# A change to a kernel

A Trainium2 kernel in raw Bass. Each change is traced through the code before it is run; then its result is given, and at the end why.

## The inputs

The reference program's inputs, by name, type and shape:

~~~text
x: float32 [6250, 256]
src: int32 [106250]
dst: int32 [106250]
node_type_24: int32 [6250]
L0_gnn_emb: float32 [24, 256]
L0_gnn_le_W1: float32 [1024, 512]
L0_gnn_le_b1: float32 [1024]
L0_gnn_ln_g: float32 [1024]
L0_gnn_ln_b: float32 [1024]
L0_gnn_le_W2: float32 [256, 1024]
L0_gnn_le_b2: float32 [256]
L0_gnn_W1: float32 [256, 256]
L0_gnn_al1: float32 [4, 64]
L0_gnn_ar1: float32 [4, 64]
L0_gnn_b1: float32 [256]
L0_gnn_W2: float32 [256, 256]
L0_gnn_al2: float32 [4, 64]
L0_gnn_ar2: float32 [4, 64]
L0_gnn_b2: float32 [256]
L0_ffn_W_fx: float32 [256, 512]
L0_ffn_b_fx: float32 [512]
L0_ffn_W_x: float32 [256, 512]
L0_ffn_b_x: float32 [512]
L0_ffn_W_slice: float32 [64, 64]
L0_ffn_b_slice: float32 [64]
L0_ffn_W_q: float32 [64, 64]
L0_ffn_W_k: float32 [64, 64]
L0_ffn_W_v: float32 [64, 64]
L0_ffn_W_out: float32 [512, 256]
L0_ffn_b_out: float32 [256]
L0_ffn_temperature: float32 [1, 8, 1, 1]
~~~

## The kernel

This version passes the check below. Parts that the changes do not touch are left out, as marked.

~~~python
from contextlib import ExitStack
import concourse.bass as bass
from concourse import mybir
ALU = mybir.AluOpType
ACT = mybir.ActivationFunctionType
AX = mybir.AxisListType
F32 = mybir.dt.float32
BF16 = mybir.dt.bfloat16
I32 = mybir.dt.int32
DVE_ONLY = (mybir.EngineType.DVE,)
ACT_ONLY = (mybir.EngineType.Activation,)
P = 128
N, E, D = 6250, 106250, 256
HEADS, HID = 4, 64
CLASSES = 24
# ... lines 16 to 22 stand in the diff
NB = ET // TPB
PAIRS = NB // 2
EPP = EP // P
ROW = D + 2 * HEADS
NW = NT * P + P
BIG = 1e30
LN_EPS = 1e-5
SLOPE = 0.2
RING = 4
SH, SD, SG = 8, 64, 64
INNER = SH * SD
RESERVED = 2 * TPB
class Core:
    def __init__(self, nc, ctx, dram):
        self.nc, self.ctx, self.d = nc, ctx, dram
    def sem(self, name):
        return self.ctx.enter_context(self.nc.semaphore(name))
    def sb(self, name, shape, dt=F32):
        return self.ctx.enter_context(self.nc.sbuf_tensor(name, shape, dt))
def sems(nc, ctx, *names):
    return [ctx.enter_context(nc.semaphore(n)) for n in names]
def over_tiles(eng, body):
    body(0, 0)
    with eng.Fori(0, (NT - 1) // 2) as k:
        body(2 * k + 1, 1)
        body(2 * k + 2, 0)
def bcast_rows(ap, parts, n):
    return bass.AP(ap.tensor, ap.offset, [[0, parts], [1, n]])
def constants_and_weights(c):
    nc, d = c.nc, c.d
    with ExitStack() as ctx:
        def sb(name, shape, dt=F32):
            return ctx.enter_context(nc.sbuf_tensor(name, shape, dt))
        emb3 = sb("emb3", [P, 2, 3, 32])
        w1b = sb("w1b", [P, 2, FF])
        b1_bc = sb("b1_bc", [96, FF])
        table = sb("table", [96, FF])
        rest = sb("rest", [96, FF])
        parts = sb("parts", [96, 3, FF], BF16)
        gw = [sb(f"gw{i}", [P, 2, D]) for i in range(2)]
        attn = [sb(f"attn{i}", [P, 2, 2 * HEADS]) for i in range(2)]
        gext1 = sb("gext1", [P, 2, ROW])
        le2 = sb("le2", [P, 2, FF])
        le2_b = sb("le2_b", [P, 2])
        le2_bw = sb("le2_bw", [P, 2, P])
        wxT = sb("wxT", [SD, SH, D])
        wsl = sb("wsl", [SD, SG])
        bx = sb("bx", [SD, SH])
        bx_w = sb("bx_w", [SD, SH, P])
        bsl = sb("bsl", [P, SG])
        temp = sb("temp", [P, SH])
        src_i = sb("src_i", [P, 7, P], I32)
        dst_i = sb("dst_i", [P, 7, P], I32)
        src_f = sb("src_f", [P, 7, P])
        dst_f = sb("dst_f", [P, 7, P])
        rel_f = sb("rel_f", [P, 7, P])
        base_f = sb("base_f", [1, ET])
        ends = sb("ends", [HEADS, 3, ET], I32)
        same = sb("same", [HEADS, 3, ET])
        one_row = sb("one_row", [1, P])
        iota_i = sb("iota_i", [P, P], I32)
        nid_i = sb("nid_i", [P, NT + 1], I32)
        seq = sb("seq", [P, EPP + 1], I32)
        zeros = sb("zeros", [P, 2048])
        pm = [ctx.enter_context(nc.psum_tensor(f"pm{i}", [P, 512], F32)) for i in range(8)]
        (loaded, weights_in, attn_in, pool_done, v_step, p_step, a_step, zeroed) = sems(
            nc, ctx, "loaded", "weights_in", "attn_in", "pool_done", "v_step", "p_step", "a_step", "zeroed")
        n_loaded = [0]
        PE = ["table", "attn1", "attn2", "fused0", "fused1", "fused2", "fused3", "fused4", "fused5", "fused6",
              "fused7", "bias1", "slices0", "slices1", "slice_bias", "base"] + [f"idx{g}" for g in range(7)]
        pe_at = {n: i + 1 for i, n in enumerate(PE)}
        with nc.Block() as block:
            @block.sync
            def _(sp):
# ... lines 97 to 99 left out
                with nc.allow_non_contiguous_dma(reason="short vectors"):
# ... lines 101 to 124 left out
                    load(c.base[:], bass.AP(dst_at.tensor, dst_at.offset + 1, [[0, 1], [P, ET]]))
                    for i, at in enumerate((1, 0, P)):
                        load(ends[:, i, :], bass.AP(dst_at.tensor, dst_at.offset + at, [[0, HEADS], [P, ET]]))
# ... lines 128 to 147 left out
            def _(pool):
# ... lines 149 to 153 left out
                nc.gpsimd.affine_select(out=c.ident[:], in_=c.ident[:], compare_op=ALU.not_equal, fill=1.0, base=0,
                                        pattern=[[-1, P]], channel_multiplier=1).then_inc(pool_done, 1)
                nc.gpsimd.iota(iota_i[:], [[1, P]], base=0, channel_multiplier=0).then_inc(pool_done, 1)
                nc.gpsimd.iota(nid_i[:], [[P, NT + 1]], base=0, channel_multiplier=1).then_inc(pool_done, 1)
            @block.vector
            def _(dve):
# ... lines 160 to 170 left out
                link(V.tensor_copy(c.iota[:], iota_i[:]))
# ... lines 172 to 179 left out
                link(V.tensor_copy(c.to_rows[:, 0:2, :].rearrange("p a (b f) -> p (a b) f", b=2),
                                   c.is_head[:].unsqueeze(2).broadcast_to([P, HEADS, HID])))
                link(V.tensor_copy(c.to_rows[:, 2, 0:HEADS], c.is_head[:]))
                link(V.tensor_copy(c.head_rows[:].rearrange("p (h f) -> p h f", h=HEADS),
                                   c.ident[0:HEADS, 0:HEADS].unsqueeze(2).broadcast_to([HEADS, HEADS, HID])))
                link(V.tensor_copy(c.head_parts[:].rearrange("p (t h) -> p t h", h=HEADS),
                                   c.ident[0:HEADS, 0:HEADS].unsqueeze(1).broadcast_to([HEADS, TPB, HEADS])))
                assert n[0] == 14
                dve.wait_ge(loaded, n_loaded[0])
                link(V.tensor_copy(base_f[:], c.base[:]))
# ... lines 190 to 196 left out
                link(V.tensor_tensor(same[:, 0, :], ends[:, 0, :], ends[:, 1, :], ALU.is_equal))
                link(V.tensor_tensor(same[:, 1, :], ends[:, 0, :], ends[:, 2, :], ALU.is_equal))
                link(V.tensor_tensor(same[:, 2, :], same[:, 0, :], same[:, 1, :], ALU.mult))
                link(V.tensor_scalar(c.go_on[:], same[:, 0, :], -1.0, BIG, ALU.add, ALU.mult))
                link(V.tensor_scalar(c.pass_on[:], same[:, 2, :], -1.0, BIG, ALU.add, ALU.mult))
                link(V.tensor_tensor(c.not_start[:], seq[:, 1:EPP + 1], seq[:, 0:EPP], ALU.is_equal))
                link(V.tensor_copy(le2_bw[:], le2_b[:].unsqueeze(2).broadcast_to([P, 2, P])))
                link(V.tensor_copy(bx_w[:], bx[:].unsqueeze(2).broadcast_to([SD, SH, P])))
# ... lines 205 to 227 left out
                inv = c.inv_temp[:].unsqueeze(2).broadcast_to([P, SH, SG])
                for k in range(2):
                    dve.wait_ge(p_step, pe_at[f"slices{k}"])
                    link(V.tensor_tensor(c.wc[:, k, :].rearrange("p (h g) -> p h g", h=SH),
                                         pm[k][:].rearrange("p (h g) -> p h g", h=SH), inv, ALU.mult))
                dve.wait_ge(p_step, pe_at["slice_bias"])
                cb = c.wc_bias[:].rearrange("p (h g) -> p h g", h=SH)
                link(V.tensor_tensor(cb, pm[7][:].rearrange("p (h g) -> p h g", h=SH),
                                     bsl[:].unsqueeze(1).broadcast_to([P, SH, SG]), ALU.add))
                link(V.tensor_tensor(cb, cb, inv, ALU.mult))
                dve.wait_ge(p_step, pe_at["base"])
                link(V.tensor_copy(c.base_bc[:, 0:512], pm[2][:]))
                link(V.tensor_copy(c.base_bc[:, 512:ET], pm[3][:, 0:ET - 512]))
                for g in range(7):
# ... lines 242 to 245 left out
                    link(V.tensor_copy(c.rel[:, g * P:g * P + rows], q[:, 256:256 + rows]))
# ... lines 247 to 292 left out
def encode(c):
    nc, d = c.nc, c.d
    with ExitStack() as ctx:
        def sb(name, shape, dt=F32):
            return ctx.enter_context(nc.sbuf_tensor(name, shape, dt))
# ... lines 298 to 327 left out
        with nc.Block() as block:
            @block.sync
            def _(sp):
                def store(j, q):
                    sp.wait_ge(fe_ready, j + 1)
                    sp.dma_start(d["table1"][bass.ds(j * P, P), :], fe[q][:]).then_inc(stored[q], 16)
                def load(j, q, n=P):
                    sp.wait_ge(free_x, j + 1)
                    sp.dma_start(x[q][0:n, :], d["x"][bass.ds(j * P, n), :]).then_inc(in_[q], 16)
                    at = d["labels"]
                    sp.dma_start(lab[q][:], at[bass.ds(j * P, P)].unsqueeze(0).broadcast_to([96, P])).then_inc(in_[q], 16)
# ... lines 339 to 376 left out
            def _(dve):
                V = nc.vector
                def norm_x(j, q):
# ... lines 380 to 382 left out
                    V.tensor_scalar(hot[q][:], lab[q][:], c.klass[0:96, :], None, ALU.is_equal).then_inc(hot_ready, 1)
# ... lines 384 to 386 left out
                    V.tensor_scalar(junk[:], c.base_bc[:], c.nid[:, bass.ds(j, 1)], 0.0, ALU.is_lt, ALU.add,
# ... lines 388 to 395 left out
                    V.tensor_scalar(xn[q][:], x[q][:], s[:, 6:7], s[:, 9:10], ALU.subtract,
                                    ALU.mult).then_inc(xn_ready, 1)
                    dve.wait_ge(xn_ready, j + 1)
                    dve.sem_inc(free_x, 1)
                def norm_z(j, q):
# ... lines 401 to 410 left out
                    V.scalar_tensor_tensor(out=s[:, 26:27], in0=s[:, 22:23], scalar=-1.0, in1=s[:, 25:26],
                                           op0=ALU.mult, op1=ALU.mult).then_inc(scale_z, 1)
                    dve.wait_ge(scale_z, j + 1)
                    V.tensor_scalar(zn[q][:, 0:512], p_z[q][:, 0, :], s[:, 25:26], s[:, 26:27], ALU.mult,
                                    ALU.add).then_inc(zn_ready, 1)
                def edge_start(j, q):
# ... lines 417 to 419 left out
                    V.tensor_scalar(junk[:, 0:P], rows[q][:], c.nid[:, bass.ds(j, 1)], 0.0, ALU.is_lt, ALU.add,
                                    accum_out=cnt[q][:]).then_inc(counted, 1)
                    dve.wait_ge(counted, 2 * j + 1)
                    V.scalar_tensor_tensor(out=start_f[q][:], in0=tile_f[q][:], scalar=float(P), in1=cnt[q][:],
                                           op0=ALU.mult, op1=ALU.add).then_inc(counted, 1)
                    dve.wait_ge(counted, 2 * j + 2)
                    V.tensor_copy(start_i[q][:], start_f[q][:]).then_inc(start_ready, 1)
                    V.tensor_copy(c.start[:, bass.ds(j, 1)], start_f[q][:])
# ... lines 428 to 451 left out
            def _(act):
# ... lines 453 to 459 left out
                def mid(j, q):
# ... lines 461 to 464 left out
                    A(zn[q][:, 512:1024], p_z[q][:, 1, :], ACT.Identity, bias=s[:, 26:27],
                      scale=s[:, 25:26]).then_inc(zn_ready, 1)
                def tail(j, q):
                    for h in range(2):
                        act.wait_ge(zT_done, 2 * j + h + 1)
                        for i in range(4):
                            k = 4 * h + i
                            a = A(yT[q][:, k * P:(k + 1) * P], p_zT[:, h, i * P:(i + 1) * P], ACT.Relu,
                                  bias=c.ln_b[:, k:k + 1], scale=c.ln_g[:, k:k + 1])
# ... lines 474 to 506 left out
                            t = T(p_zT[:, h, i * P:(i + 1) * P], zn[q][:, k * P:(k + 1) * P], c.ident[:])
                        t.then_inc(zT_done, 1)
                def fe_mm(j, q):
                    pe.wait_ge(yT_ready, 2 * j + 2)
                    if not (isinstance(j, int) and j == 0):
                        pe.wait_ge(fe_ready, j)
                    for k in range(8):
                        m = M(p_fe[:, 0:ROW], yT[q][:, k * P:(k + 1) * P], c.fused[:, k, :], start=k == 0, stop=k == 7)
                    m.then_inc(fe_done, 1)
                xT(0, 0)
                z(0, 0)
                with pe.Fori(0, (NT - 1) // 2) as k:
                    xT(2 * k + 1, 1)
                    zT(2 * k, 0)
                    z(2 * k + 1, 1)
                    fe_mm(2 * k, 0)
                    xT(2 * k + 2, 0)
                    zT(2 * k + 1, 1)
                    z(2 * k + 2, 0)
                    fe_mm(2 * k + 1, 1)
                zT(NT - 1, 0)
                fe_mm(NT - 1, 0)
def edges(c, layer):
    nc, d = c.nc, c.d
    with ExitStack() as ctx:
        def sb(name, shape, dt=F32):
            return ctx.enter_context(nc.sbuf_tensor(f"{name}_{layer}", shape, dt))
        def two(name, shape, dt=F32):
            return [sb(f"{name}{i}", shape, dt) for i in range(2)]
        rows = two("rows", [P, TPB, ROW])
        scaled = sb("scaled", [P, RING, D])
        window = sb("window", [P, RING, P])
        idx_now = two("idx_now", [P, TPB], I32)
        er = two("er_now", [BP, P])
        el = sb("el", [P, BP])
        dst_i = two("dst_i", [BP, P + 2], I32)
        cut = sb("cut", [BP, P + 1])
        fst = sb("fst", [BP, P])
        e0 = sb("e0", [BP, P])
        e = sb("e", [BP, P])
        run_max = sb("run_max", [BP, P])
        node_max = sb("node_max", [BP, P])
        full_max = sb("full_max", [BP, P])
        down = sb("down", [BP, P])
        prob = sb("prob", [BP, P])
        last_max = sb("last_max", [BP, TPB])
        carried = sb("carried", [HEADS, NB * TPB + 1])
        brought = sb("brought", [HEADS, TPB])
        spread_junk = sb("spread_junk", [BP, TPB])
        carry = sb("carry", [BP, 1])
        fade = sb("fade", [BP, 1])
        fade_t = sb("fade_t", [BP, TPB])
        wt = two("wt", [P, BP])
        fades = two("fades", [P, 3, TPB])
        kept = sb("kept", [P, 2, 3])
        er_at = sb("er_at", [P, EPP, HEADS])
        spread = sb("spread", [P, HEADS, EPP])
        first_id = sb("first_id", [P, 1], I32)
        first_row = sb("first_row", [P, ROW])
        first = sb("first", [P, RING, 3])
        p_part = [ctx.enter_context(nc.psum_tensor(f"p_part{i}_{layer}", [P, 512], F32)) for i in range(RING)]
        p_e = ctx.enter_context(nc.psum_tensor(f"p_e_{layer}", [P, 512], F32))
        p_carry = ctx.enter_context(nc.psum_tensor(f"p_carry_{layer}", [P, 512], F32))
        p_w = ctx.enter_context(nc.psum_tensor(f"p_w_{layer}", [P, 512], F32))
        p_fade = ctx.enter_context(nc.psum_tensor(f"p_fade_{layer}", [P, 512], F32))
        names = ["idx_ready", "el_ready", "eT_done", "link", "last_ready", "last_done", "brought_ready",
                 "brought_done", "down_ready", "carry_ready", "exp_done", "fade_done", "fade_ready", "w_done",
                 "fadeT_done", "w_ready", "scaled_ready", "mm_done", "kept_ready", "taken", "fixed",
                 "copied", "psum_zero"]
        S = dict(zip(names, sems(nc, ctx, *(f"{n}_{layer}" for n in names))))
# ... lines 577 to 582 stand in the diff
            def _(sp):
                def load(b, q):
                    sp.wait_ge(S["down_ready"], b + 1)
                    ee, dd = d[f"er_edge{layer}"], d["dst_seq"]
                    sp.dma_start(er[q][:], ee.rearrange("h (b t e) -> b t h e", t=TPB, e=P)[bass.ds(b, 1)].rearrange(
                        "b t h e -> (b t) h e")).then_inc(loaded[q], 16)
                    sp.dma_start(dst_i[q][:], d["dst_over"][bass.ds(b * TPB, TPB), :].unsqueeze(1).broadcast_to(
                        [TPB, HEADS, P + 2])).then_inc(loaded[q], 16)
                at = d["dst_seq"]
                with nc.allow_non_contiguous_dma(reason="one id per partition"):
                    sp.dma_start(first_id[:], bass.AP(at.tensor, at.offset + 1, [[EPP, P], [1, 1]])).then_inc(moved, 16)
                sp.wait_ge(moved, 16)
                sp.dma_start(er_at[:], d[f"er_start{layer}"].rearrange("(p a) h -> p a h", p=P)).then_inc(moved, 16)
                for h in range(HEADS):
                    sp.wait_ge(scanned, h + 1)
                    sp.dma_start(d[f"er_edge{layer}"][h].rearrange("(p a) -> p a", p=P), spread[:, h, :]).then_inc(moved, 16)
                sp.wait_ge(moved, 16 * (2 + HEADS))
                sp.sem_inc(S["down_ready"], 2)
                with sp.Fori(0, PAIRS) as k:
                    load(2 * k, 0)
                    load(2 * k + 1, 1)
            @block.gpsimd
            def _(pool):
                pool.wait_ge(moved, 16)
                nc.gpsimd.indirect_dma_start(
                    out=first_row[:], out_offset=None, in_=d[f"table{layer}"],
                    in_offset=bass.IndirectOffsetOnAxis(ap=first_id[:], axis=0)).then_inc(row_in, 16)
                with pool.Fori(0, PAIRS) as k:
                    for q in range(2):
                        b = 2 * k + q
                        pool.wait_ge(S["idx_ready"], b + 1)
                        for s in range(TPB):
                            if s % 4 == 0:
                                pool.wait_ge(S["scaled_ready"], b * TPB + s + 4)
                            pool.nop(nofuse=True)
                            nc.gpsimd.indirect_dma_start(
                                out=rows[q][:, s, :], out_offset=None, in_=d[f"table{layer}"],
                                in_offset=bass.IndirectOffsetOnAxis(ap=idx_now[q][:, s:s + 1], axis=0)
                            ).then_inc(gathered[q], 16)
            @block.vector
            def _(dve):
                V = nc.vector
                LINKS = 7
                def index(b, q):
                    V.tensor_copy(idx_now[q][:], c.idx[:, bass.ds(b * TPB, TPB)]).then_inc(S["idx_ready"], 1)
# ... lines 628 to 650 stand in the diff
                    def carries():
                        dve.wait_ge(S["last_done"], b + 1)
# ... lines 653 to 679 stand in the diff
                def take(i, s):
# ... lines 681 to 713 stand in the diff
                index(1, 1)
                dve.wait_ge(moved, 32)
                dve.wait_ge(row_in, 16)
                for h in range(HEADS):
                    V.tensor_tensor_scan(spread[:, h, :], c.not_start[:], er_at[:, :, h],
                                         first_row[:, D + HEADS + h:D + HEADS + h + 1],
                                         ALU.mult, ALU.add).then_inc(scanned, 1)
                if layer == 1:
                    V.memset(c.acc[:], 0.0).then_inc(S["psum_zero"], 1)
                V.memset(carried[:, 0:1], -BIG).then_inc(S["psum_zero"], 1)
                for r in range(RING):
                    V.memset(p_part[r][:], 0.0).then_inc(S["psum_zero"], 1)
                dve.wait_ge(S["psum_zero"], ZEROED)
                dve.sem_inc(S["fixed"], 1)
                for _, step in sorted(prep(0, 0).items()):
                    step()
                with dve.Fori(0, PAIRS - 1) as k:
                    batch(2 * k, 0, True, more=True)
                    batch(2 * k + 1, 1, True, more=True)
                batch(NB - 2, 0, True)
                batch(NB - 1, 1, False)
            @block.scalar
            def _(act):
                A = nc.scalar.activation
                def prep(b, q):
                    def pick():
                        act.wait_ge(gathered[q], (b + 2 - q) * 8 * TPB)
                        A(el[:].rearrange("p (t h) -> p t h", h=HEADS), rows[q][:, :, D:D + HEADS],
                          ACT.Copy).then_inc(S["el_ready"], 1)
                    def probs():
                        act.wait_ge(S["down_ready"], b + 3)
                        A(prob[:], down[:], ACT.Exp).then_inc(S["exp_done"], 1)
                        A(fade[:], full_max[:, 0:1], ACT.Exp, bias=carry[:], scale=-1.0).then_inc(S["fade_done"], 1)
                    def copy_out():
                        act.wait_ge(S["w_done"], b + 1)
                        A(wt[q][:], p_w[:, 0:BP], ACT.Copy).then_inc(S["w_ready"], 1)
# ... lines 750 to 763 stand in the diff
                        A(c.acc[:, :, bass.ds(at[s % 8] + 1, P - 1)],
                          p_part[s % RING][:, 0:3 * P].rearrange("p (a n) -> p a n", a=3)[:, :, 1:P],
                          ACT.Copy).then_inc(S["copied"], 1)
                        if s in steps:
                            steps[s]()
                act.sem_inc(S["copied"], RING)
                for _, step in sorted(prep(0, 0).items()):
                    step()
                with act.Fori(0, PAIRS - 1) as k:
                    batch(2 * k, 0, True)
                    batch(2 * k + 1, 1, True)
                batch(NB - 2, 0, True)
                batch(NB - 1, 1, False)
            @block.tensor
            def _(pe):
                M, T = nc.tensor.matmul, nc.tensor.transpose
                def prep(b, q):
                    def eT():
                        pe.wait_ge(S["el_ready"], b + 1)
                        pe.nop(nofuse=True)
                        T(p_e[0:BP, 0:P], el[:], c.ident[:]).then_inc(S["eT_done"], 1)
                    def last():
                        pe.wait_ge(S["last_ready"], b + 1)
                        pe.nop(nofuse=True)
                        M(p_carry[0:HEADS, 0:TPB], c.is_head[0:BP, :], last_max[:], start=True,
                          stop=True).then_inc(S["last_done"], 1)
                    def bring():
                        pe.wait_ge(S["brought_ready"], b + 1)
                        pe.nop(nofuse=True)
                        M(p_carry[0:BP, 64:64 + TPB], c.head_parts[:], brought[:], start=True,
                          stop=True).then_inc(S["brought_done"], 1)
                    def turn():
                        pe.wait_ge(S["exp_done"], b + 1)
                        pe.nop(nofuse=True)
                        T(p_w[:, 0:BP], prob[:], c.ident[0:BP, 0:BP]).then_inc(S["w_done"], 1)
                    def fades_():
                        pe.wait_ge(S["fade_ready"], b + 1)
                        pe.nop(nofuse=True)
# ... lines 802 to 808 stand in the diff
                        i = b * TPB + s
                        r = s % RING
                        pe.wait_ge(S["scaled_ready"], i + RESERVED + 1)
                        pe.wait_ge(S["copied"], i + 1)
                        for a in range(2):
                            M(p_part[r][:, a * P:(a + 1) * P], scaled[:, r, a * P:(a + 1) * P], window[:, r, :],
                              start=True, stop=True)
                        M(p_part[r][0:HEADS, 2 * P:3 * P], wt[q][:, HEADS * s:HEADS * s + HEADS], window[:, r, :],
                          start=True, stop=True).then_inc(S["mm_done"], 1)
                        if s in steps:
                            steps[s]()
                pe.sem_inc(S["mm_done"], RING)
                pe.sem_inc(S["scaled_ready"], RESERVED)
                pe.wait_ge(S["psum_zero"], ZEROED)
                for _, step in sorted(prep(0, 0).items()):
                    step()
                with pe.Fori(0, PAIRS - 1) as k:
                    batch(2 * k, 0, True)
                    batch(2 * k + 1, 1, True)
                batch(NB - 2, 0, True)
                batch(NB - 1, 1, False)
def end_of_layer(c, ctx, tag, block_bias):
    nc = c.nc
    def sb(name, shape):
        return ctx.enter_context(nc.sbuf_tensor(f"{name}_{tag}", shape, F32))
    flat = sb("flat", [P, NT * HEADS])
    inv_now = [sb(f"inv_now{i}", [HEADS, P]) for i in range(2)]
    avg = [sb(f"avg{i}", [P, 2, P]) for i in range(2)]
    hT = [sb(f"hT{i}", [P, 2, P]) for i in range(2)]
    p_inv = [ctx.enter_context(nc.psum_tensor(f"p_inv{i}_{tag}", [P, 512], F32)) for i in range(2)]
    moved, inv_ready, inv_picked, inv_done, avg_ready, hT_ready = sems(
        nc, ctx, *(f"{n}_{tag}" for n in ("moved", "inv_ready", "inv_picked", "inv_done", "avg_ready", "hT_ready")))
    def move_sums(sp):
        sums = c.acc[0:HEADS, 2, 0:NT * P]
        by_head, by_part = c.d["weight_sums"], c.d["weight_sums"].rearrange("h (a n) -> (h a) n", a=P // HEADS)
        sp.dma_start(by_head, sums).then_inc(moved, 16)
        sp.wait_ge(moved, 16)
        sp.dma_start(flat[:], by_part).then_inc(moved, 16)
        sp.wait_ge(inv_ready, 2)
        sp.dma_start(by_part, flat[:]).then_inc(moved, 16)
        sp.wait_ge(moved, 48)
        sp.dma_start(sums, by_head).then_inc(moved, 16)
    def invert(dve):
        dve.wait_ge(moved, 32)
        nc.vector.tensor_scalar(flat[:], flat[:], 1e-9, None, ALU.max).then_inc(inv_ready, 1)
        dve.wait_ge(inv_ready, 1)
        nc.vector.reciprocal(flat[:], flat[:]).then_inc(inv_ready, 1)
    def pick(act, j, q):
        if isinstance(j, int) and j == 0:
            act.wait_ge(moved, 64)
        nc.scalar.activation(inv_now[q][:], c.acc[0:HEADS, 2, bass.ds(j * P, P)], ACT.Copy).then_inc(inv_picked, 1)
    def spread(pe, j, q):
        pe.wait_ge(inv_picked, j + 1)
        for a in range(2):
            m = nc.tensor.matmul(p_inv[q][:, a * P:(a + 1) * P], c.head_rows[:, a * P:(a + 1) * P],
                                 inv_now[q][:], start=True, stop=True)
        m.then_inc(inv_done, 1)
    def average(dve, j, q):
        dve.wait_ge(inv_done, j + 1)
        nc.vector.tensor_tensor(avg[q][:], c.acc[:, 0:2, bass.ds(j * P, P)],
                                p_inv[q][:, 0:2 * P].rearrange("p (a n) -> p a n", a=2), ALU.mult).then_inc(avg_ready, 1)
    def relu(act, j, q):
        act.wait_ge(avg_ready, j + 1)
        for a in range(2):
            i = nc.scalar.activation(hT[q][:, a, :], avg[q][:, a, :], ACT.Relu,
                                     bias=c.gat_b[:, block_bias, a:a + 1])
        i.then_inc(hT_ready, 1)
    def ends(act):
        pick(act, 0, 0)
        with act.Fori(0, (NT - 1) // 2) as k:
            pick(act, 2 * k + 1, 1)
            relu(act, 2 * k, 0)
            pick(act, 2 * k + 2, 0)
            relu(act, 2 * k + 1, 1)
        relu(act, NT - 1, 0)
    return hT, hT_ready, move_sums, invert, spread, average, ends
def second_features(c):
    nc, d = c.nc, c.d
    with ExitStack() as ctx:
# ... lines 888 to 894 left out
        with nc.Block() as block:
            @block.sync
            def _(sp):
                def store(j, q):
                    sp.wait_ge(fe_ready, j + 1)
                    sp.dma_start(d["table2"][bass.ds(j * P, P), :], fe[q][:]).then_inc(stored[q], 16)
# ... lines 901 to 919 left out
            def _(dve):
                def features(j, q):
# ... lines 922 to 924 left out
                    nc.vector.tensor_copy(start_i[q][:], c.start[:, bass.ds(j, 1)])
# ... lines 926 to 956 left out
def join(c):
    nc, d = c.nc, c.d
    with ExitStack() as ctx:
        def two(name, shape):
            return [ctx.enter_context(nc.sbuf_tensor(f"{name}{i}", shape, F32)) for i in range(2)]
# ... lines 962 to 968 left out
        h_done, x2_ready, stat, var_ready, kept, std_ready = sems(
            nc, ctx, "h_done", "x2_ready", "stat", "jvar_ready", "var_kept", "jstd_ready")
        with nc.Block() as block:
            @block.sync
            def _(sp):
                def load(j, q, n=P):
                    sp.dma_start(x[q][0:n, :], d["x"][bass.ds(j * P, n), :]).then_inc(in_[q], 16)
                def store(j, q):
                    sp.wait_ge(x2_ready, j + 1)
                    sp.dma_start(d["x2"][bass.ds(j * P, P), :], x2[q][:]).then_inc(stored[q], 16)
# ... lines 979 to 992 left out
            def _(dve):
# ... lines 994 to 1001 left out
                def variance(j, q):
# ... lines 1003 to 1009 left out
                    V.tensor_copy(c.mean[:, bass.ds(j, 1)], s[:, 6:7])
                    V.tensor_copy(c.rstd[:, bass.ds(j, 1)], s[:, 7:8]).then_inc(kept, 1)
# ... lines 1012 to 1027 left out
            def _(act):
                ends(act)
                act.wait_ge(kept, NT)
                nc.scalar.activation(c.rstd[:], c.rstd[:], ACT.Sqrt, bias=c.eps[:]).then_inc(std_ready, 1)
            @block.tensor
            def _(pe):
                def turn(j, q):
# ... lines 1035 to 1039 left out
                with pe.Fori(0, (NT - 1) // 2) as k:
                    spread(pe, 2 * k + 1, 1)
                    turn(2 * k, 0)
                    spread(pe, 2 * k + 2, 0)
                    turn(2 * k + 1, 1)
                turn(NT - 1, 0)
def slice_block(c):
    nc, d = c.nc, c.d
    with ExitStack() as ctx:
        def sb(name, shape, dt=F32):
            return ctx.enter_context(nc.sbuf_tensor(name, shape, dt))
# ... lines 1051 to 1062 left out
def slice_weights(c, x2, swT, p_sum, bank):
    nc, d = c.nc, c.d
    with ExitStack() as ctx:
        def two(name, shape):
            return [ctx.enter_context(nc.sbuf_tensor(f"{name}{i}", shape, F32)) for i in range(2)]
# ... lines 1068 to 1082 left out
        def wide(v):
            return v.unsqueeze(2).broadcast_to([P, SH, SG])
        with nc.Block() as block:
            @block.sync
            def _(sp):
                def load(j, q):
                    if not (isinstance(j, int) and j < 2):
                        sp.wait_ge(in_[q], (j - q) * 8)
                    sp.dma_start(x2[:, bass.ds(j, 1), :].rearrange("p a n -> p (a n)"),
                                 d["x2"][bass.ds(j * P, P), :]).then_inc(in_[q], 16)
# ... lines 1093 to 1101 left out
            def _(dve):
                V = nc.vector
                def norm(j, r):
                    q = r % 2
                    dve.wait_ge(in_[q], (j - q) * 8 + 16)
                    V.tensor_scalar(xn[r][:, 0:D], x2[:, bass.ds(j, 1), :].rearrange("p a n -> p (a n)"),
                                    c.mean[:, bass.ds(j, 1)], c.rstd[:, bass.ds(j, 1)], ALU.subtract,
                                    ALU.mult).then_inc(xn_ready, 1)
# ... lines 1110 to 1143 left out
            def _(pool):
# ... lines 1145 to 1147 left out
                def weigh(j, q):
                    pool.wait_ge(inv_ready, j + 1)
                    nc.gpsimd.tensor_tensor(sw[q][:].rearrange("p (h g) -> p h g", h=SH), ex[q][:], wide(inv[q][:]),
                                            ALU.mult).then_inc(sw_ready, 1)
# ... lines 1152 to 1162 left out
            def _(act):
# ... lines 1164 to 1170 left out
                def keep(j, q):
                    act.wait_ge(t_done, j + 1)
                    A(swT[:, :, bass.ds(j * P, P)], p_t[:].rearrange("p (k n) -> p k n", k=4),
                      ACT.Copy).then_inc(swT_ready, 1)
                def tile(j, q, ahead=4):
                    if ahead > 3:
                        copy_x(j + 3, 1 - q)
                    keep(j, q)
# ... lines 1179 to 1190 left out
            def _(pe):
# ... lines 1192 to 1199 left out
                def logits(j, q):
                    pe.wait_ge(xT_ready, j + 1)
                    if not (isinstance(j, int) and j < 2):
                        pe.wait_ge(logit_ready, j - 1)
                    for k in range(2):
                        m = M(p_l[q][:], xnT[q][:, k, :], c.wc[:, k, :], start=k == 0, stop=k == 1)
                    m.then_inc(l_done, 1)
                def slices(j, r, first=False, last=False):
                    pe.wait_ge(sw_ready, j + 1)
                    q = r % 2
                    n = TAIL if last else P
                    for s in range(4):
                        M(p_sum[s][:, 0:D + 1], sw[q][0:n, s * P:(s + 1) * P], xn[r][0:n, :], start=first, stop=last)
                    if not first:
# ... lines 1214 to 1217 left out
                def tile(j, r, ahead=4):
                    if ahead > 2:
                        logits(j + 2, r % 2)
                    if ahead > 3:
                        turn_x(j + 3, (r + 3) % 4)
                    slices(j, r, first=isinstance(j, int) and j == 0, last=ahead == 1)
# ... lines 1224 to 1226 left out
                logits(0, 0)
                turn_x(2, 2)
                logits(1, 1)
# ... lines 1230 to 1236 left out
def slice_attention(c, vp, p_sum, bank):
    nc, d = c.nc, c.d
    with ExitStack() as ctx:
        def sb(name, shape, dt=F32):
            return ctx.enter_context(nc.sbuf_tensor(name, shape, dt))
# ... lines 1242 to 1256 left out
        PE = ["meanT", "tokT", "qT", "kT", "v", "lg", "prT", "oT", "vp"]
# ... lines 1258 to 1263 left out
        with nc.Block() as block:
            @block.sync
            def _(sp):
                for k in range(2):
                    sp.dma_start(wfx[:, k, :], d["W_fx"][k * P:(k + 1) * P, :]).then_inc(loaded, 16)
                sp.dma_start(bfx[:], d["b_fx"].unsqueeze(0)).then_inc(loaded, 16)
# ... lines 1270 to 1273 left out
            def _(dve):
# ... lines 1275 to 1282 left out
                for s in range(4):
                    i = V.tensor_scalar(mean[:, s, :], p_sum[s][:, 0:D + 1], inv[:, s, :], None, ALU.mult)
# ... lines 1285 to 1294 left out
                step("low", V.tensor_tensor(heads(lg), bank[3][0:SD, :].rearrange("p (h g) -> p h g", h=SH),
                                            top[:].unsqueeze(2).broadcast_to([SG, SH, SG]), ALU.subtract))
# ... lines 1297 to 1299 left out
                step("pr", V.tensor_tensor(heads(pr), heads(ex), itot[:].unsqueeze(2).broadcast_to([SG, SH, SG]), ALU.mult))
# ... lines 1301 to 1310 left out
            def _(act):
                act.wait_ge(v_step, dv("low"))
                nc.scalar.activation(ex[:], lg[:], ACT.Exp, scale=float(SD) ** -0.5).then_inc(exp_done, 1)
            @block.tensor
            def _(pe):
                M, T = nc.tensor.matmul, nc.tensor.transpose
                at = [slice(h * SG, (h + 1) * SG) for h in range(SH)]
# ... lines 1318 to 1325 left out
                for h in range(SH):
                    for k in range(2):
                        M(bank[3][0:SD, at[h]], wfx[:, k, at[h]], meanT[:, k, at[h]], start=k == 0, stop=False)
                    i = M(bank[3][0:SD, at[h]], bfx[:, at[h]], share[:, at[h]], start=False, stop=True)
# ... lines 1330 to 1333 left out
                for h in range(SH):
                    i = M(bank[2][0:SG, at[h]], tokT[:, at[h]], wv[:], start=True, stop=True)
                i.then_inc(p_step, 1)
                pe.wait_ge(v_step, dv("kT"))
                for h in range(SH):
                    i = M(bank[3][0:SG, at[h]], qT[:, at[h]], kT[:, at[h]], start=True, stop=True)
                i.then_inc(p_step, 1)
                pe.wait_ge(v_step, dv("pr"))
                for h in range(SH):
                    i = T(bank[0][0:SG, at[h]], pr[:, at[h]], c.ident[0:SG, 0:SG])
                i.then_inc(p_step, 1)
                pe.wait_ge(v_step, dv("prT"))
                for h in range(SH):
                    i = M(bank[1][0:SD, at[h]], v[:, at[h]], prT[:, at[h]], start=True, stop=True)
                i.then_inc(p_step, 1)
                pe.wait_ge(v_step, dv("oT"))
                for h in range(SH):
                    i = M(p_sum[h // 2][0:SG, (h % 2) * D:(h % 2 + 1) * D], oT[:, at[h]], wo[:, h, :], start=True, stop=True)
                i.then_inc(p_step, 1)
def output(c, x2, swT, vp):
    nc, d = c.nc, c.d
    with ExitStack() as ctx:
        def two(name, shape):
            return [ctx.enter_context(nc.sbuf_tensor(f"{name}{i}", shape, F32)) for i in range(2)]
# ... lines 1358 to 1363 left out
        with nc.Block() as block:
            @block.scalar
            def _(act):
                def copy(j, q):
                    if not (isinstance(j, int) and j < 2):
                        act.wait_ge(y_done, j - 1)
                    nc.scalar.activation(w[q][:], swT[:, :, bass.ds(j * P, P)], ACT.Copy).then_inc(w_ready, 1)
# ... lines 1371 to 1377 left out
            def _(pool):
                def add(j, q):
                    if not (isinstance(j, int) and j < 2):
                        pool.wait_ge(y_ready, j - 1)
                    nc.gpsimd.tensor_tensor(xb[q][:], x2[:, bass.ds(j, 1), :].rearrange("p a n -> p (a n)"), c.b_out[:],
# ... lines 1383 to 1419 left out
            def _(sp):
                def store(j, q, n=P):
                    sp.wait_ge(y_ready, j + 1)
                    sp.dma_start(d["out"][bass.ds(j * P, n), :], y[q][0:n, :]).then_inc(stored[q], 16)
# ... lines 1424 to 1429 left out
def build(nc, dram):
    with ExitStack() as ctx:
# ... lines 1432 to 1435 left out
        c.iota = c.sb("iota", [P, P])
# ... lines 1437 to 1444 left out
        with ExitStack() as gnn:
            c.ctx = gnn
            c.idx = c.sb("idx", [P, ET], I32)
            c.rel = c.sb("rel", [P, ET])
            c.base = c.sb("base", [1, ET], I32)
# ... lines 1450 to 1453 left out
            c.is_tile = c.sb("is_tile", [P, TPB])
# ... lines 1455 to 1473 left out
            c.acc = c.sb("acc", [P, 3, NW])
# ... lines 1475 to 1482 left out
def kernel(**inputs):
# ... lines 1484 to 1488 left out
    arrays = {
        "x": inputs["x"],
        "src": np.concatenate([src, np.zeros(pad, src.dtype)]).reshape(ET, P),
        "dst": np.concatenate([dst, np.full(pad, N, dst.dtype)]).reshape(ET, P),
        "dst_seq": np.concatenate([np.full(1, -1, dst.dtype), dst, np.full(pad + 1, N, dst.dtype)]),
        "labels": np.concatenate([np.asarray(inputs["node_type_24"]), np.zeros(NT * P - N, np.int32)]),
# ... lines 1495 to 1513 left out
    dram["out"] = nc.dram_tensor("out_0", [N, D], F32, kind="ExternalOutput").ap()
    build(nc, dram)
    return run_bass_kernel_spmd(nc, [arrays], core_ids=[0]).results[0]["out_0"]
~~~

## The check

Each version is built for the chip and then run in the instruction-level simulator with its race detector on. The run must end, and the outputs must be finite and agree with the reference within bounds. A version can fail by a data race, a semaphore race, a deadlock, NaN or inf, wrong values, a read of memory that it has not written, or a refusal by the build. The simulator fills memory that was never written with NaN and refuses most reads of bytes that still belong to an earlier tile. The race detector takes semaphore waits and drains, with what follows from them, as order. Queue order serves between TensorE's matmuls and transposes, except in the row-tile case below; on another engine it does not order a compute instruction's write after an earlier compute instruction's read, whatever the distance. It also counts as data races, when nothing orders them, two engines on one PSUM bank and 32-partition quadrant, reads included; two matmuls from different row tiles of one tiling mode into one bank and quadrant; and two Pool instructions in which different Q7 cores both read or both write the same 16 partitions, the cores being counted from each operand's start partition. A wait on an engine's compute instruction covers its earlier compute instructions. Most reads of SBUF or PSUM bytes last written under another tensor's name are refused, padding included.

## Change 1, to the kernel above

~~~diff
--- before.py
+++ after.py
@@ -16,7 +16,7 @@
 FF = 1024
 NT = -(-N // P)
 TAIL = N - (NT - 1) * P
-TPB = 16
+TPB = 26
 BP = TPB * HEADS
 ET = 832
 EP = ET * P
@@ -577,6 +577,7 @@
         moved, row_in, scanned = sems(nc, ctx, *(f"{n}_{layer}" for n in ("er_moved", "row_in", "scanned")))
         gathered = sems(nc, ctx, *(f"gathered{i}_{layer}" for i in range(2)))
         loaded = sems(nc, ctx, *(f"batch_in{i}_{layer}" for i in range(2)))
+        PREP = TPB - 22
         ZEROED = RING + (2 if layer == 1 else 1)
         with nc.Block() as block:
             @block.sync
@@ -628,23 +629,28 @@
                 def prep(b, q):
                     def links(k):
                         dve.wait_ge(S["link"], b * LINKS + k)
-                    def logits():
+                    def borders():
                         dve.wait_ge(loaded[q], (b + 2 - q) * 16)
                         V.tensor_tensor(cut[:], dst_i[q][:, 1:P + 2], dst_i[q][:, 0:P + 1],
                                         ALU.not_equal).then_inc(S["link"], 1)
                         V.tensor_scalar(fst[:], dst_i[q][:, 1:P + 1], dst_i[q][:, 1:2], -BIG, ALU.not_equal, ALU.mult)
+                    def sum_():
                         links(1)
                         V.tensor_scalar(cut[:], cut[:], -BIG, None, ALU.mult).then_inc(S["link"], 1)
                         dve.wait_ge(S["eT_done"], b + 1)
                         V.tensor_tensor(e0[:], p_e[0:BP, 0:P], er[q][:], ALU.add).then_inc(S["link"], 1)
+                    def leak():
                         links(3)
                         V.scalar_tensor_tensor(out=e[:], in0=e0[:], scalar=SLOPE, in1=e0[:], op0=ALU.mult,
                                                op1=ALU.max).then_inc(S["link"], 1)
+                    def forth():
                         links(4)
                         V.tensor_tensor_scan(run_max[:], cut[:, 0:P], e[:], -BIG, ALU.add, ALU.max).then_inc(S["link"], 1)
+                    def back():
                         links(5)
                         V.tensor_tensor_scan(node_max[:, ::-1], cut[:, :0:-1], run_max[:, ::-1], -BIG, ALU.add,
                                              ALU.max).then_inc(S["link"], 1)
+                    def last():
                         links(6)
                         V.tensor_scalar(last_max[:], c.is_tile[0:BP, :], node_max[:, P - 1:P], None,
                                         ALU.mult).then_inc(S["last_ready"], 1)
@@ -653,27 +659,32 @@
                         V.tensor_tensor_scan(carried[:, bass.ds(b * TPB + 1, TPB)], c.pass_on[:, bass.ds(b * TPB, TPB)],
                                              p_carry[0:HEADS, 0:TPB], carried[:, bass.ds(b * TPB, 1)], ALU.add,
                                              ALU.max).then_inc(S["link"], 1)
+                    def bring():
                         links(7)
                         V.tensor_tensor(brought[:], carried[:, bass.ds(b * TPB, TPB)], c.go_on[:, bass.ds(b * TPB, TPB)],
                                         ALU.add).then_inc(S["brought_ready"], 1)
-                    def shift():
+                    def own():
                         dve.wait_ge(S["brought_done"], b + 1)
                         V.tensor_tensor_reduce(spread_junk[:], p_carry[0:BP, 64:64 + TPB], c.is_tile[0:BP, :], 1.0, 0.0,
                                                ALU.mult, ALU.add, carry[:]).then_inc(S["carry_ready"], 1)
+                    def full():
                         dve.wait_ge(S["carry_ready"], 2 * b + 1)
                         V.scalar_tensor_tensor(out=full_max[:], in0=fst[:], scalar=carry[:], in1=node_max[:],
                                                op0=ALU.add, op1=ALU.max).then_inc(S["carry_ready"], 1)
+                    def shift():
                         dve.wait_ge(S["carry_ready"], 2 * b + 2)
                         V.tensor_tensor(down[:], e[:], full_max[:], ALU.subtract).then_inc(S["down_ready"], 1)
                     def fade_():
                         dve.wait_ge(S["fade_done"], b + 1)
                         V.tensor_scalar(fade_t[:], c.is_tile[0:BP, :], fade[:], None, ALU.mult).then_inc(S["fade_ready"], 1)
-                    return {2: logits, 5: carries, 8: shift, 10: fade_}
-                def scale(i, b, q, s):
-                    r = s % RING
+                    return {PREP + 1: borders, PREP + 2: sum_, PREP + 3: leak, PREP + 4: forth, PREP + 5: back,
+                            PREP + 6: last, PREP + 8: carries, PREP + 9: bring, PREP + 11: own, PREP + 12: full,
+                            PREP + 13: shift, PREP + 15: fade_}
+                def make_window(i, s):
                     dve.wait_ge(S["mm_done"], i + 1)
-                    V.tensor_scalar(window[:, r, :], c.iota[:], c.rel[:, bass.ds(i, 1)], None, ALU.is_equal)
-                    V.tensor_tensor(scaled[:, r, :].rearrange("p (h f) -> p h f", h=HEADS),
+                    V.tensor_scalar(window[:, s % RING, :], c.iota[:], c.rel[:, bass.ds(i, 1)], None, ALU.is_equal)
+                def scale(q, s):
+                    V.tensor_tensor(scaled[:, s % RING, :].rearrange("p (h f) -> p h f", h=HEADS),
                                     rows[q][:, s, 0:D].rearrange("p (h f) -> p h f", h=HEADS),
                                     wt[q][:, HEADS * s:HEADS * s + HEADS].unsqueeze(2).broadcast_to([P, HEADS, HID]),
                                     ALU.mult).then_inc(S["scaled_ready"], 1)
@@ -681,33 +692,38 @@
                     dve.wait_ge(S["mm_done"], i + RING + 1)
                     V.tensor_copy(first[:, s % RING, :].unsqueeze(2), p_part[s % RING][:, 0:3 * P].rearrange(
                         "p (a n) -> p a n", a=3)[:, :, 0:1]).then_inc(S["taken"], 1)
-                def fix(i, q, s, at):
-                    col = c.acc[:, :, bass.ds(at, 1)]
-                    k = kept[:, s % 2, :].unsqueeze(2)
+                def keep(i, q, s, at):
                     dve.wait_ge(S["copied"], i + RING)
                     dve.wait_ge(S["fixed"], i + 1)
-                    V.tensor_tensor(k, col, fades[q][:, :, s:s + 1], ALU.mult).then_inc(S["kept_ready"], 1)
+                    V.tensor_tensor(kept[:, s % 2, :].unsqueeze(2), c.acc[:, :, bass.ds(at, 1)], fades[q][:, :, s:s + 1],
+                                    ALU.mult).then_inc(S["kept_ready"], 1)
+                def fix(i, s, at):
                     dve.wait_ge(S["taken"], i + 1)
                     dve.wait_ge(S["kept_ready"], i + 1)
-                    V.tensor_tensor(col, k, first[:, s % RING, :].unsqueeze(2), ALU.add).then_inc(S["fixed"], 1)
+                    V.tensor_tensor(c.acc[:, :, bass.ds(at, 1)], kept[:, s % 2, :].unsqueeze(2),
+                                    first[:, s % RING, :].unsqueeze(2), ALU.add).then_inc(S["fixed"], 1)
                 def batch(b, q, ahead, more=False):
                     steps = prep(b + 1, 1 - q) if ahead else {}
                     dve.wait_ge(S["w_ready"], 2 * b + 2)
                     if more:
                         dve.wait_ge(gathered[q], (b + 2 - q) * 8 * TPB)
                         index(b + 2, q)
-                    scale(b * TPB, b, q, 0)
-                    scale(b * TPB + 1, b, q, 1)
+                    for s in range(2):
+                        make_window(b * TPB + s, s)
+                        scale(q, s)
                     for s in range(TPB):
                         i = b * TPB + s
                         if s % 8 == 0:
                             at = nc.values_load_multi_w_load_instructions(
-                                c.base[0:1, bass.ds(i, 8)], engines=DVE_ONLY, min_val=0, max_val=N,
+                                c.base[0:1, bass.ds(i, min(8, TPB - s))], engines=DVE_ONLY, min_val=0, max_val=N,
                                 skip_runtime_bounds_check_because="a node's number")[1]
+                        take(i, s)
+                        keep(i, q, s, at[s % 8])
                         if s + 2 < TPB:
-                            scale(i + 2, b, q, s + 2)
-                        take(i, s)
-                        fix(i, q, s, at[s % 8])
+                            make_window(i + 2, s + 2)
+                        fix(i, s, at[s % 8])
+                        if s + 2 < TPB:
+                            scale(q, s + 2)
                         if s in steps:
                             steps[s]()
                 index(0, 0)
@@ -750,14 +766,14 @@
                         act.wait_ge(S["fadeT_done"], b + 1)
                         A(fades[q][:].rearrange("p a t -> p (a t)"), p_fade[:, 0:3 * TPB],
                           ACT.Copy).then_inc(S["w_ready"], 1)
-                    return {0: pick, 9: probs, 12: copy_out}
+                    return {PREP: pick, PREP + 14: probs, PREP + 17: copy_out}
                 def batch(b, q, ahead):
                     steps = prep(b + 1, 1 - q) if ahead else {}
                     for s in range(TPB):
                         i = b * TPB + s
                         if s % 8 == 0:
                             at = nc.values_load_multi_w_load_instructions(
-                                c.base[0:1, bass.ds(i, 8)], engines=ACT_ONLY, min_val=0, max_val=N,
+                                c.base[0:1, bass.ds(i, min(8, TPB - s))], engines=ACT_ONLY, min_val=0, max_val=N,
                                 skip_runtime_bounds_check_because="a node's number")[1]
                         act.wait_ge(S["taken"], i + 1)
                         act.wait_ge(S["copied"], i + RING)
@@ -802,7 +818,7 @@
                         for a in range(3):
                             m = M(p_fade[:, a * TPB:(a + 1) * TPB], c.to_rows[0:BP, a, :], fade_t[:], start=True, stop=True)
                         m.then_inc(S["fadeT_done"], 1)
-                    return {1: eT, 4: last, 7: bring, 10: turn, 11: fades_}
+                    return {PREP + 1: eT, PREP + 7: last, PREP + 10: bring, PREP + 15: turn, PREP + 16: fades_}
                 def batch(b, q, ahead):
                     steps = prep(b + 1, 1 - q) if ahead else {}
                     for s in range(TPB):
~~~

### Trace

1. Inventory, in diff order.
 - `TPB` 16→26: `BP` 64→104, `NB` 52→32, `PAIRS` 26→16, `RESERVED` 32→52. It resizes `rows`, `wt`, `fades`, `idx_now` and the [BP, ...] buffers.
 - `PREP = TPB - 22` = 4 offsets the step keys.
 - DVE `prep`: four steps become twelve, at s = 5 to 19. Semaphores `link`, `last_ready`, `brought_ready`, `carry_ready`, `down_ready`, `fade_ready`.
 - `scale` splits into `make_window` and `scale` (`window`, `scaled`, waits on `mm_done`).
 - `fix` splits into `keep` and `fix` (`kept`, `first`, `acc`). The DVE batch order changes and the `base` load width becomes `min(8, TPB - s)`.
 - ACT: keys 4, 18, 21 and the same load width.
 - PE: keys 5, 11, 14, 19, 20.

2. Shapes. 832 / 26 = 32 exactly, an even count. BP = 104 fits in 128 partitions. `p_fade` uses 78 columns. `p_carry` uses 0:26 and 64:90, disjoint and inside 512. The base load at s = 24 takes 2 values and `at[s % 8]` then uses entries 0 and 1. The last index is 831, inside ET. Closed.

3. Does the larger SBUF footprint fit? `rows` grows from 33792 to 54912 bytes. The printed edge buffers add up to 54912 rows + 4096 scaled + 2048 window + 13312 er_at + 13312 spread + 3332 carried + 4096 for eight of the ten [BP,P] buffers + about 6200 for the others, near 101300. `acc` is 76800 and `idx`, `rel`, `base` 9984; `go_on`, `pass_on`, `not_start` would be 9984 more. Several allocations and lifetimes stand in lines left out (1437 to 1473), such as `base_bc` and the weights. The total cannot be formed, and the margin to about 208 KiB looks narrow. This stays a risk.

4. DVE chain. `link` goes up seven times per batch: cut, scaled cut, e0, e, run_max, node_max, carried. `LINKS = 7` matches, and `links(1)`, `links(3)` to `links(7)` name the right producers. `fst` is written without an increment, but `links(2)`-like cover is given by the later instruction's `link` reached before `full`. `full` then waits `carry_ready` 2b+1, far behind it. Closed.

5. Can the steps deadlock? In batch b: ACT `pick` at s = 4, PE `eT` at 5, DVE `sum_` at 6. DVE `last` is at 10, PE `last` at 11, `carries` at 12. `bring` is at 13 on DVE and 14 on PE; `own` is at 15. `shift` is at 17, `probs` at 18, `turn` at 19, `fade_` at 19, `fades_` at 20, `copy_out` at 21. PE at step s needs `scaled` tile s, issued by DVE at trip s-2. ACT at 18 needs `take(18)`, before DVE's `fade_` at 19. Every wait points to an earlier step, so no cycle.

6. Gather. At s = 24 the pool waits `b * TPB + 28`. For b = 1 that is 54, against a reserve of 52, so it needs scales 0 and 1, which batch 0 issues in its prologue before `pick` at s = 4. Its waits cover the reuse of `rows[q]`. `gathered` per batch is 26 × 16 = 416, and `(b + 2 - q) * 8 * TPB` is 416 for b = 0. Closed.

7. `keep`/`fix` order. `keep(i)` reads column `at`, while ACT copy i writes `at + 1` onwards, disjoint. Its wait `copied >= i + RING` covers copy i-1. Copy i+1 waits `taken >= i + 2`, and `take(i+1)` comes after `fix(i)`. `kept` alternates by s % 2, and 26 is even. Closed.

8. Ring slots. Everything is indexed by `s % RING`, and 26 % 4 = 2. In batch 0, s = 24 and 25 use slots 0 and 1. In batch 1, s = 0 and 1 (i = 26, 27) use slots 0 and 1 again: distance 2, not 4. Do the waits still cover reuse?

9. `window` and `scaled`. `make_window(26)` waits only `mm_done >= 27`, meaning tiles through 22 given the initial 4. But DVE has already passed `take(25)`, which waits `mm_done >= 25 + RING + 1` = 30, so matmul 25 is done. Both buffers are safe. For `first[1]`, `keep(26)` would wait `fixed >= 27` only after `take(26)`; `take(27)` follows it, so slot 1 is free. For slot 0, `keep(25)` waited `fixed >= 26`, covering fix 24 before `take(26)`. Closed.

10. `p_part` slot 0, tile 26 after tile 24. PE waits `copied >= 27`, only 23 real copies, tiles 0 to 22. It also waits `scaled_ready >= 26 + 52 + 1`. `scale(26)` follows `keep(25)`, which waited `copied >= 29`, or 25 copies, through tile 24. So ACT's read of tile 24 is ordered before matmul 26. Closed by that DVE wait.

11. `p_part` slot 1, tile 27 after tile 25. PE waits `copied >= 28`: 24 copies, through tile 23. It waits `scaled_ready` for `scale(27)`, issued in the batch 1 prologue. Before that, DVE's strongest wait on ACT's copies is `keep(25)` at 29, covering tile 24 only. `keep(26)`, which waits 30, comes after `scale(27)`.

12. Is copy 25 ordered some other way? The prologue wait `w_ready >= 2 * b + 2` = 4 for b = 1 is met by ACT at s = 21, before copy 25. `gathered[1] >= 416` comes from gathers whose `scaled_ready` conditions do not involve copy 25. `fix(25)` waits `taken` and `kept_ready`, both DVE's own. PE's steps end at s = 20. Nothing makes PE wait for the increment to 30.

13. ACT's `c.acc[...] <- p_part[1][...]` for i = 25 starts after `take(25)`. Meanwhile DVE runs keep, fix and the prologue scales, and PE may issue `M(p_part[1][:, ...])` for tile 27. That is a PE write against an ACT read of the same bytes and bank. The Trainium skill's PSUM page says two engines on one bank and quadrant must be kept apart and that the chip does not arbitrate. In the passing form 16 % 4 = 0, so the distance stayed 4 and `copied >= i + 1` was exact.

14. It recurs at every batch boundary, in the first instance between batch 0 and batch 1 of layer 1. The missing order does not depend on timing, since a detector that goes by waits sees no path from copy 25 to matmul 27.

15. Weighing. The unordered reuse of `p_part[1]` is certain from printed lines. The SBUF space of step 3 would be met earlier, at the build, but cannot be established. Deadlock and index faults closed. The forecast is a data race on a PSUM bank between PE and ACT.

Verdict before the run: it fails with a data race (chance of passing: 5 in 100).

### Result

The version failed with a data race.

~~~text
PsumBankConflict: PSUM bank conflict (core 0): PE WRITE(p_part1_1) and the earlier Activation READ(p_part1_1) both use PSUM bank 1, partitions 0-31, and nothing orders them: the earlier instruction is Activation instruction #624 and engine PE is only synchronized with Activation instructions through #623.
Prior Instruction I-4234 : ACT Activation out=[dt.float32@acc_set:R[Activation_tmp_4232][[19200, 128], [6400, 3], [1, 127]]] in=[dt.float32@p_part1_1_set+1:[[512, 128], [128, 3], [1, 127]], 0, 1, 0] func=ActivationFunctionType.Copy  update:S[copied_1]++1
Current Instruction I-5514 :  PE Matmult wait:S[copied_1]>=R[PE_tmp_5511] out=[dt.float32@p_part1_1_set:[[512, 128], [1, 128]]] in=[dt.float32@window_1_set+128:[[512, 128], [1, 128]], dt.float32@scaled_1_set+256:[[1024, 128], [1, 128]]] start_tensor_calc=True stop_tensor_calc=True tile_size=(128, 128) tile_position=(0, 0) 
~~~

## Trying a fix

Steps 11 to 13 found this fault. `PE WRITE(p_part1_1)` is tile 27's first matmul in layer 1; `Activation READ(p_part1_1)`, instruction #624, is copy 25. PE's ordering through #623 stops at copy 24. Slots must therefore advance across batches, for every ring buffer.

~~~diff
--- before.py
+++ after.py
@@ -685,5 +685,5 @@
                     V.tensor_scalar(window[:, s % RING, :], c.iota[:], c.rel[:, bass.ds(i, 1)], None, ALU.is_equal)
                 def scale(q, s):
-                    V.tensor_tensor(scaled[:, s % RING, :].rearrange("p (h f) -> p h f", h=HEADS),
+                    V.tensor_tensor(scaled[:, (q * TPB + s) % RING, :].rearrange("p (h f) -> p h f", h=HEADS),
                                     rows[q][:, s, 0:D].rearrange("p (h f) -> p h f", h=HEADS),
                                     wt[q][:, HEADS * s:HEADS * s + HEADS].unsqueeze(2).broadcast_to([P, HEADS, HID]),
@@ -710,5 +710,5 @@
                         index(b + 2, q)
                     for s in range(2):
-                        make_window(b * TPB + s, s)
+                        make_window(b * TPB + s, q * TPB + s)
                         scale(q, s)
                     for s in range(TPB):
@@ -718,9 +718,9 @@
                                 c.base[0:1, bass.ds(i, min(8, TPB - s))], engines=DVE_ONLY, min_val=0, max_val=N,
                                 skip_runtime_bounds_check_because="a node's number")[1]
-                        take(i, s)
+                        take(i, q * TPB + s)
                         keep(i, q, s, at[s % 8])
                         if s + 2 < TPB:
-                            make_window(i + 2, s + 2)
-                        fix(i, s, at[s % 8])
+                            make_window(i + 2, q * TPB + s + 2)
+                        fix(i, q * TPB + s, at[s % 8])
                         if s + 2 < TPB:
                             scale(q, s + 2)
@@ -779,5 +779,5 @@
                         act.wait_ge(S["copied"], i + RING)
                         A(c.acc[:, :, bass.ds(at[s % 8] + 1, P - 1)],
-                          p_part[s % RING][:, 0:3 * P].rearrange("p (a n) -> p a n", a=3)[:, :, 1:P],
+                          p_part[(q * TPB + s) % RING][:, 0:3 * P].rearrange("p (a n) -> p a n", a=3)[:, :, 1:P],
                           ACT.Copy).then_inc(S["copied"], 1)
                         if s in steps:
@@ -824,5 +824,5 @@
                     for s in range(TPB):
                         i = b * TPB + s
-                        r = s % RING
+                        r = (q * TPB + s) % RING
                         pe.wait_ge(S["scaled_ready"], i + RESERVED + 1)
                         pe.wait_ge(S["copied"], i + 1)
~~~

Two batches hold 52 tiles, a multiple of `RING`, and q is the batch's parity, so `(q * TPB + s) % RING` equals i % 4. Reuse is again four tiles apart, which `copied >= i + 1` and `mm_done >= i + 1` cover. `kept` keeps its parity because 26 is even. No buffer or count grows. The remaining risk is a slot user in a line left out, or a later fault that the early stop hid; passing is likely. Chance of passing: 90 in 100.

The patched version passed the check.

The pass confirms that slots that run on across batches, with `(q * TPB + s) % RING`, close the race in the simulator's runs; the patched version was not run on a chip. The patch cures the fault and gives up no part of the change. "for every ring buffer" overstates the need: step 9 had cleared `window`, `scaled` and `first`, so only `p_part` needed a cure. Nor "must" the slots advance: a PE wait on `copied` that covers copy 25 before tile 27 would also order the two (not run). The tile and copy numbers are inferred.

## Why change 1 failed

The deciding rule stands in the message and in the Trainium skill's PSUM page: two engines may use one bank and quadrant only in order. That page adds that the hardware does not arbitrate and that colliding reads mostly return wrong data, so a chip is exposed too (not run). Before the change, PE's own `copied` wait protected each reuse of a `p_part` slot, without DVE's help.

The trace in hindsight. Steps 8 to 14 decided it; step 11's count, with 24 copies by PE's own wait and 25 through DVE's, fits the message's gap. Step 10 rightly cleared slot 0, and step 9 rightly cleared `window`, `scaled` and `first`. Step 3 rested on left-out allocations; the failing version built, and the patched version keeps the same sizes, so its space doubt is settled. The patched version also bears out step 5 on deadlock.

To carry over. When a batch size changes, check that it is a multiple of every ring indexed by the position inside the batch. If it is not, recount, at the batch boundary, which old reader each counting wait covers for each reused slot.
